# The attention pass's step loop is fully unrolled: one body covers all 32 steps and `run` emits them straight through

A Trainium2 kernel in raw Bass, reviewed for correctness before it was run.

## The reference

~~~python
import numpy as np
import jax
import jax.numpy as jnp
def _softmax(x, axis=-1):
    return jax.nn.softmax(x, axis=axis)
def _gelu(x):
    return jax.nn.gelu(x, approximate=True)
def _silu(x):
    return jax.nn.silu(x)
def _sigmoid(x):
    return jax.nn.sigmoid(x)
def _layernorm(x, axis=-1, eps=1e-05):
    m = jnp.mean(x, axis=axis, keepdims=True)
    v = jnp.var(x, axis=axis, keepdims=True)
    return (x - m) / jnp.sqrt(v + eps)
def _scatter_add(tgt, idx, src, axis=0):
    return tgt.at[idx].add(src)
def _segment_sum(src, seg, n):
    return jax.ops.segment_sum(src, seg, n)
kernel_name = 'mk_pixart_seq_d2_seqx_r2_ecfdef'
def setup_inputs(seed: int=0):
    np.random.seed(seed)
    _w = jnp.asarray
    def _rec_inputs():
        import jax
        import jax.numpy as jnp
        _rk = jax.random.key(seed)
        x = -0.0003929 + 0.9999 * jax.random.normal(jax.random.fold_in(_rk, 1), (2, 2048, 512), jnp.float32)
        _lenS = 2048 - jax.random.randint(jax.random.fold_in(_rk, 7), (2,), 0, max(1, 2048 // 4) + 1, jnp.int32)
        _lenS2 = 77 - jax.random.randint(jax.random.fold_in(_rk, 8), (2,), 0, max(1, 77 // 4) + 1, jnp.int32)
        _ctx_1024P = jax.random.normal(jax.random.fold_in(_rk, 11), (2, 16, 512), jnp.float32)
        _ctx_1024c = jax.random.dirichlet(jax.random.fold_in(_rk, 511), 0.3 * jnp.ones((16,), jnp.float32), (2, 77))
        _ctx_1024t = jnp.einsum('bsk,bkd->bsd', _ctx_1024c, _ctx_1024P)
        _ctx_1024t = _ctx_1024t * jax.lax.rsqrt(jnp.mean(jnp.square(_ctx_1024t)) + 1e-12) * 0.953939
        ctx_1024 = -1.39393e-06 + 0.999914 * (_ctx_1024t + 0.3 * jax.random.normal(jax.random.fold_in(_rk, 611), (2, 77, 512), jnp.float32))
        cond_1024 = -0.00920427 + 1.00102 * jax.random.normal(jax.random.fold_in(_rk, 12), (2, 512), jnp.float32)
        return (x, ctx_1024, cond_1024)
    x, ctx_1024, cond_1024 = _rec_inputs()
    def _L0_xcond_setup():
        import jax, jax.numpy as jnp
        import numpy as np
        EPS = 1e-05
        def _ada_ln(x, c, W_ss, b_ss):
            mu = jnp.mean(x, axis=-1, keepdims=True)
            var = jnp.mean((x - mu) ** 2, axis=-1, keepdims=True)
            h = (x - mu) / jnp.sqrt(var + EPS)
            ss = jax.nn.silu(c) @ W_ss + b_ss
            scale, bias = jnp.split(ss, 2, axis=-1)
            return (1.0 + scale)[:, None, :] * h + bias[:, None, :]
        key = jax.random.key(seed)
        ks = jax.random.split(key, 12)
        B, Lq, Lkv, H = (8, 1024, 256, 512)
        s = 0.02
        return {'x_q': jax.random.normal(ks[0], (B, Lq, H), jnp.float32), 'x_kv': jax.random.normal(ks[1], (B, Lkv, H), jnp.float32), 't_vec': jax.random.normal(ks[2], (B, H), jnp.float32), 'Wq': jax.random.normal(ks[3], (H, H), jnp.float32) * s, 'bq': jnp.zeros((H,), jnp.float32), 'Wkv': jax.random.normal(ks[4], (H, 2 * H), jnp.float32) * s, 'bkv': jnp.zeros((2 * H,), jnp.float32), 'Wp': jax.random.normal(ks[5], (H, H), jnp.float32) * s, 'bp': jnp.zeros((H,), jnp.float32), 'Wss_q': jax.random.normal(ks[6], (H, 2 * H), jnp.float32) * s, 'bss_q': jnp.zeros((2 * H,), jnp.float32), 'Wss_kv': jax.random.normal(ks[7], (H, 2 * H), jnp.float32) * s, 'bss_kv': jnp.zeros((2 * H,), jnp.float32)}
    _L0_xcond_all = _L0_xcond_setup()
    _L0_xcond_in = {k: v for k, v in _L0_xcond_all.items() if k in ('Wq', 'bq', 'Wkv', 'bkv', 'Wp', 'bp', 'Wss_q', 'bss_q', 'Wss_kv', 'bss_kv')}
    del _L0_xcond_all
    def _L1_xcond_setup():
        import jax, jax.numpy as jnp
        import numpy as np
        EPS = 1e-06
        H = 16
        def layer_norm(x, gamma=None, beta=None):
            x32 = x.astype(jnp.float32)
            mu = jnp.mean(x32, axis=-1, keepdims=True)
            var = jnp.var(x32, axis=-1, keepdims=True)
            y = (x32 - mu) * jax.lax.rsqrt(var + EPS)
            if gamma is not None:
                y = y * gamma + beta
            return y.astype(x.dtype)
        def mha(q, k, v):
            B, Nq, C = q.shape
            d = C // H
            qh = q.reshape(B, Nq, H, d)
            kh = k.reshape(B, k.shape[1], H, d)
            vh = v.reshape(B, v.shape[1], H, d)
            scores = jnp.einsum('bqhd,bkhd->bhqk', qh, kh) / jnp.sqrt(jnp.asarray(d, q.dtype))
            attn = jax.nn.softmax(scores, axis=-1)
            out = jnp.einsum('bhqk,bkhd->bqhd', attn, vh)
            return out.reshape(B, Nq, C)
        key = jax.random.key(seed)
        ks = jax.random.split(key, 24)
        B, N, C, M, Cc = (4, 1024, 512, 512, 512)
        hid = 4 * C
        s = 0.02
        return {'x': jax.random.normal(ks[0], (B, N, C), jnp.float32), 'mod': jax.random.normal(ks[1], (B, C), jnp.float32), 'context': jax.random.normal(ks[2], (B, M, Cc), jnp.float32), 'ada_w': jax.random.normal(ks[3], (C, 6 * C), jnp.float32) * s, 'ada_b': jnp.zeros((6 * C,), jnp.float32), 'qkv_w': jax.random.normal(ks[4], (C, 3 * C), jnp.float32) * s, 'qkv_b': jnp.zeros((3 * C,), jnp.float32), 'self_o_w': jax.random.normal(ks[5], (C, C), jnp.float32) * s, 'self_o_b': jnp.zeros((C,), jnp.float32), 'norm2_g': jnp.ones((C,), jnp.float32), 'norm2_b': jnp.zeros((C,), jnp.float32), 'q_w': jax.random.normal(ks[6], (C, C), jnp.float32) * s, 'q_b': jnp.zeros((C,), jnp.float32), 'kv_w': jax.random.normal(ks[7], (Cc, 2 * C), jnp.float32) * s, 'kv_b': jnp.zeros((2 * C,), jnp.float32), 'cross_o_w': jax.random.normal(ks[8], (C, C), jnp.float32) * s, 'cross_o_b': jnp.zeros((C,), jnp.float32), 'mlp_w1': jax.random.normal(ks[9], (C, hid), jnp.float32) * s, 'mlp_b1': jnp.zeros((hid,), jnp.float32), 'mlp_w2': jax.random.normal(ks[10], (hid, C), jnp.float32) * s, 'mlp_b2': jnp.zeros((C,), jnp.float32)}
    _L1_xcond_all = _L1_xcond_setup()
    _L1_xcond_in = {k: v for k, v in _L1_xcond_all.items() if k in ('ada_w', 'ada_b', 'qkv_w', 'qkv_b', 'self_o_w', 'self_o_b', 'norm2_g', 'norm2_b', 'q_w', 'q_b', 'kv_w', 'kv_b', 'cross_o_w', 'cross_o_b', 'mlp_w1', 'mlp_b1', 'mlp_w2', 'mlp_b2')}
    del _L1_xcond_all
    return {'x': x, 'ctx_1024': ctx_1024, 'cond_1024': cond_1024, 'L0_xcond_Wq': _L0_xcond_in['Wq'], 'L0_xcond_bq': _L0_xcond_in['bq'], 'L0_xcond_Wkv': _L0_xcond_in['Wkv'], 'L0_xcond_bkv': _L0_xcond_in['bkv'], 'L0_xcond_Wp': _L0_xcond_in['Wp'], 'L0_xcond_bp': _L0_xcond_in['bp'], 'L0_xcond_Wss_q': _L0_xcond_in['Wss_q'], 'L0_xcond_bss_q': _L0_xcond_in['bss_q'], 'L0_xcond_Wss_kv': _L0_xcond_in['Wss_kv'], 'L0_xcond_bss_kv': _L0_xcond_in['bss_kv'], 'L1_xcond_ada_w': _L1_xcond_in['ada_w'], 'L1_xcond_ada_b': _L1_xcond_in['ada_b'], 'L1_xcond_qkv_w': _L1_xcond_in['qkv_w'], 'L1_xcond_qkv_b': _L1_xcond_in['qkv_b'], 'L1_xcond_self_o_w': _L1_xcond_in['self_o_w'], 'L1_xcond_self_o_b': _L1_xcond_in['self_o_b'], 'L1_xcond_norm2_g': _L1_xcond_in['norm2_g'], 'L1_xcond_norm2_b': _L1_xcond_in['norm2_b'], 'L1_xcond_q_w': _L1_xcond_in['q_w'], 'L1_xcond_q_b': _L1_xcond_in['q_b'], 'L1_xcond_kv_w': _L1_xcond_in['kv_w'], 'L1_xcond_kv_b': _L1_xcond_in['kv_b'], 'L1_xcond_cross_o_w': _L1_xcond_in['cross_o_w'], 'L1_xcond_cross_o_b': _L1_xcond_in['cross_o_b'], 'L1_xcond_mlp_w1': _L1_xcond_in['mlp_w1'], 'L1_xcond_mlp_b1': _L1_xcond_in['mlp_b1'], 'L1_xcond_mlp_w2': _L1_xcond_in['mlp_w2'], 'L1_xcond_mlp_b2': _L1_xcond_in['mlp_b2']}
def reference(x, ctx_1024, cond_1024, L0_xcond_Wq, L0_xcond_bq, L0_xcond_Wkv, L0_xcond_bkv, L0_xcond_Wp, L0_xcond_bp, L0_xcond_Wss_q, L0_xcond_bss_q, L0_xcond_Wss_kv, L0_xcond_bss_kv, L1_xcond_ada_w, L1_xcond_ada_b, L1_xcond_qkv_w, L1_xcond_qkv_b, L1_xcond_self_o_w, L1_xcond_self_o_b, L1_xcond_norm2_g, L1_xcond_norm2_b, L1_xcond_q_w, L1_xcond_q_b, L1_xcond_kv_w, L1_xcond_kv_b, L1_xcond_cross_o_w, L1_xcond_cross_o_b, L1_xcond_mlp_w1, L1_xcond_mlp_b1, L1_xcond_mlp_w2, L1_xcond_mlp_b2):
    import jax
    import jax.numpy as jnp
    def _L0_xcond_ref(x_q, x_kv, t_vec, Wq, bq, Wkv, bkv, Wp, bp, Wss_q, bss_q, Wss_kv, bss_kv):
        import jax, jax.numpy as jnp
        import numpy as np
        EPS = 1e-05
        def _ada_ln(x, c, W_ss, b_ss):
            mu = jnp.mean(x, axis=-1, keepdims=True)
            var = jnp.mean((x - mu) ** 2, axis=-1, keepdims=True)
            h = (x - mu) / jnp.sqrt(var + EPS)
            ss = jax.nn.silu(c) @ W_ss + b_ss
            scale, bias = jnp.split(ss, 2, axis=-1)
            return (1.0 + scale)[:, None, :] * h + bias[:, None, :]
        B, Lq, H = x_q.shape
        Lkv = x_kv.shape[1]
        nh = 16
        dh = H // nh
        xq = _ada_ln(x_q, t_vec, Wss_q, bss_q)
        xkv = _ada_ln(x_kv, t_vec, Wss_kv, bss_kv)
        q = (xq @ Wq + bq).reshape(B, Lq, nh, dh)
        kv = (xkv @ Wkv + bkv).reshape(B, Lkv, 2, nh, dh)
        k = kv[:, :, 0]
        v = kv[:, :, 1]
        scores = jnp.einsum('bqhd,bkhd->bhqk', q, k) / jnp.sqrt(jnp.float32(dh))
        attn = jax.nn.softmax(scores, axis=-1)
        out = jnp.einsum('bhqk,bkhd->bqhd', attn, v).reshape(B, Lq, H)
        return x_q + (out @ Wp + bp)
    def _L1_xcond_ref(x, mod, context, ada_w, ada_b, qkv_w, qkv_b, self_o_w, self_o_b, norm2_g, norm2_b, q_w, q_b, kv_w, kv_b, cross_o_w, cross_o_b, mlp_w1, mlp_b1, mlp_w2, mlp_b2):
        import jax, jax.numpy as jnp
        import numpy as np
        EPS = 1e-06
        H = 16
        def layer_norm(x, gamma=None, beta=None):
            x32 = x.astype(jnp.float32)
            mu = jnp.mean(x32, axis=-1, keepdims=True)
            var = jnp.var(x32, axis=-1, keepdims=True)
            y = (x32 - mu) * jax.lax.rsqrt(var + EPS)
            if gamma is not None:
                y = y * gamma + beta
            return y.astype(x.dtype)
        def mha(q, k, v):
            B, Nq, C = q.shape
            d = C // H
            qh = q.reshape(B, Nq, H, d)
            kh = k.reshape(B, k.shape[1], H, d)
            vh = v.reshape(B, v.shape[1], H, d)
            scores = jnp.einsum('bqhd,bkhd->bhqk', qh, kh) / jnp.sqrt(jnp.asarray(d, q.dtype))
            attn = jax.nn.softmax(scores, axis=-1)
            out = jnp.einsum('bhqk,bkhd->bqhd', attn, vh)
            return out.reshape(B, Nq, C)
        C = x.shape[-1]
        m = jax.nn.silu(mod) @ ada_w + ada_b
        shift_msa, scale_msa, gate_msa, shift_mlp, scale_mlp, gate_mlp = [c[:, None, :] for c in jnp.split(m, 6, axis=-1)]
        h = layer_norm(x)
        h = h * (1.0 + scale_msa) + shift_msa
        qkv = h @ qkv_w + qkv_b
        q, k, v = jnp.split(qkv, 3, axis=-1)
        h = mha(q, k, v) @ self_o_w + self_o_b
        x = x + h * gate_msa
        h = layer_norm(x, norm2_g, norm2_b)
        q = h @ q_w + q_b
        kv = context @ kv_w + kv_b
        k, v = jnp.split(kv, 2, axis=-1)
        h = mha(q, k, v) @ cross_o_w + cross_o_b
        x = x + h
        h = layer_norm(x)
        h = h * (1.0 + scale_mlp) + shift_mlp
        h = jax.nn.gelu(h @ mlp_w1 + mlp_b1) @ mlp_w2 + mlp_b2
        x = x + h * gate_mlp
        return x
    x = _L0_xcond_ref(x, ctx_1024, cond_1024, L0_xcond_Wq, L0_xcond_bq, L0_xcond_Wkv, L0_xcond_bkv, L0_xcond_Wp, L0_xcond_bp, L0_xcond_Wss_q, L0_xcond_bss_q, L0_xcond_Wss_kv, L0_xcond_bss_kv)
    x = _L1_xcond_ref(x, cond_1024, ctx_1024, L1_xcond_ada_w, L1_xcond_ada_b, L1_xcond_qkv_w, L1_xcond_qkv_b, L1_xcond_self_o_w, L1_xcond_self_o_b, L1_xcond_norm2_g, L1_xcond_norm2_b, L1_xcond_q_w, L1_xcond_q_b, L1_xcond_kv_w, L1_xcond_kv_b, L1_xcond_cross_o_w, L1_xcond_cross_o_b, L1_xcond_mlp_w1, L1_xcond_mlp_b1, L1_xcond_mlp_w2, L1_xcond_mlp_b2)
    return x
_drawn_inputs = setup_inputs
def setup_inputs(seed=0):
    import zlib
    import numpy as np
    out = dict(_drawn_inputs(seed))
    spreads = {'L0_xcond_bq': (0.0, 2.0),
     'L0_xcond_bkv': (0.0, 0.1),
     'L0_xcond_bp': (0.0, 0.1),
     'L0_xcond_bss_q': (0.0, 0.8),
     'L0_xcond_bss_kv': (0.0, 0.343),
     'L1_xcond_ada_b': (0.0, 0.1),
     'L1_xcond_qkv_b': (0.0, 0.606),
     'L1_xcond_self_o_b': (0.0, 0.28),
     'L1_xcond_norm2_g': (1.0, 0.6),
     'L1_xcond_norm2_b': (0.0, 0.8),
     'L1_xcond_q_b': (0.0, 2.0),
     'L1_xcond_kv_b': (0.0, 0.1),
     'L1_xcond_cross_o_b': (0.0, 0.1),
     'L1_xcond_mlp_b1': (0.0, 0.545),
     'L1_xcond_mlp_b2': (0.0, 0.276)}
    factors = {'L0_xcond_Wq': 6.137, 'L0_xcond_Wss_q': 8.0, 'L1_xcond_qkv_w': 2.687, 'L1_xcond_q_w': 6.68}
    for name, (base, spread) in spreads.items():
        noise = np.random.default_rng([zlib.crc32(name.encode()), seed]).standard_normal(out[name].shape)
        drawn = base * np.exp(spread * noise) if base else spread * noise
        out[name] = jnp.asarray(drawn.astype(out[name].dtype))
    for name, factor in factors.items():
        out[name] = (out[name] * factor).astype(out[name].dtype)
    return out
~~~

## The kernel before

This version passed the check below.

Parts that the change does not touch are left out, as marked.

~~~python
from contextlib import ExitStack
import numpy as np
import concourse.bass as bass
from concourse import mybir
F32 = mybir.dt.float32
F32R = mybir.dt.float32r
ALU = mybir.AluOpType
ACT = mybir.ActivationFunctionType
AX = mybir.AxisListType
P = 128
B, T, C = 2, 2048, 512
S = 77
HEADS, DH = 16, 32
HID = 4 * C
KT = C // P
HT = HID // P
W = 512
CHUNKS = T // W
TT = W // P
GH = P // DH
GROUPS = HEADS // GH
SCALE = DH ** -0.5
PARTS = [(0, 0), (0, 1), (1, 0)]
DMA = 16
MODS = (2 + 2 + 6 + 1) * KT
# ... lines 26 to 29 left out
class Weights:
    def __init__(self, nc, ctx, name, shape):
        self.raw = ctx.enter_context(nc.sbuf_tensor(name, [P] + shape, F32))
# ... lines 33 to 36 left out
def conditioning(nc, d, mod, gates, kv, preload):
    NS, NA = 2 * C // P, 6 * C // P
    with nc.cleanup_on_exit(), ExitStack() as ctx:
        sb = lambda n, s, t=F32: ctx.enter_context(nc.sbuf_tensor("cn_" + n, s, t))
        sem = lambda n: nc.alloc_semaphore("cn_" + n)
        ps = ctx.enter_context(nc.psum_tensor("cn_ps", [P, 8, W], F32))
# ... lines 43 to 75 left out
        SMALL = 15
        GROUPS_OF_MODS = [(0, [0, 1, 2, 3]), (4, [0, 1, 2, 3]), (8, [0, 1])]
        @block.sync
        def _(sp):
            with nc.allow_non_contiguous_dma(reason="short vectors, once"):
                for b in range(B):
                    sp.dma_start(cond[:, :, b], column(d["cond_1024"][b])).then_inc(small_in, DMA)
# ... lines 83 to 113 left out
        def _(pe):
# ... lines 115 to 124 left out
            def mod_rows(group, bank):
                first, chunks = GROUPS_OF_MODS[group]
                for t in range(KT):
                    for x in chunks:
                        c = first + x
                        w = wss[:, c // 2, t, c % 2 * C:(c % 2 + 1) * C] if c < 4 else ada[:, t, (c - 4) * C:(c - 3) * C]
                        mm = pe.matmul(ps[x * DH:(x + 1) * DH, bank, :], act_pad[:, t], w, start=(t == 0), stop=(t == KT - 1),
# ... lines 132 to 185 left out
        def _(dve):
# ... lines 187 to 209 left out
            def add_bias(group, bank):
                first, chunks = GROUPS_OF_MODS[group]
                n = len(chunks)
                dve.wait_ge(mods_done, group + 1)
                for t in range(KT):
                    by_chunk = lambda ap: ap[:, first * KT:(first + n) * KT].rearrange("p (x t) b -> p t x b", t=KT)[:, t]
                    ins = dve.tensor_tensor(by_chunk(mod), ps[:, bank, t * P:t * P + n * DH].rearrange("p (x r) -> p x r", r=DH)[:, :, 0:B],
                                            by_chunk(bias[:].unsqueeze(2).to_broadcast([P, 2 * NS + NA, B])), ALU.add)
# ... lines 218 to 250 left out
class Split:
    def __init__(self, nc, ctx, name, shape):
        self.hi = ctx.enter_context(nc.sbuf_tensor(name + "_hi", [P] + shape, F32R))
        self.raw = ctx.enter_context(nc.sbuf_tensor(name, [P] + shape, F32))
        self.lo = nc.alloc_sbuf_tensor_at(name + "_lo", [P] + shape, F32R, offset=nc.sbuf_base - 4 * int(np.prod(shape)))
def cross_pass(nc, d, name, x_in, x_out, own, k_in, v_in, q_mid, norm_q, norm_u, q_bias, b_out, u_out, raw, preload):
    N = B * CHUNKS
    G = GROUPS
    UNITS = GROUPS * TT
    KE = S + 1
    NW = raw.raw.shape[1]
    W_Q, W_O = NW - 2, NW - 1
    XR = 3
    HR = GH
    UR = 4 if own is None else 3
    place = lambda n: (n // CHUNKS, n % CHUNKS)
    has = lambda n: 0 <= n < N
    SLOTS = range(-2, N + 3)
    if own is None:
        PROJECTIONS = (("out", -1, 0), ("out", -1, 1), ("out", -1, 2), ("out", -1, 3), ("query", 1, 0), ("query", 1, 1), ("query", 1, 2), ("query", 1, 3))
        TURNS = ((2, -2, 2), (2, -2, 3), (1, 1, 0), (1, 1, 1), (1, 1, 2), (1, 1, 3), (2, -1, 0), (2, -1, 1))
    else:
        PROJECTIONS = (("own", 1, 1), ("own", 1, 2), ("own", 1, 3), ("out", -1, 0), ("out", -1, 1), ("out", -1, 2), ("out", -1, 3), ("query", 1, 0), ("query", 1, 1), ("query", 1, 2), ("query", 1, 3), ("own", 2, 0))
        TURNS = ((2, -2, 2), (2, -2, 3), (1, 1, 0), (1, 1, 1), (1, 1, 2), (1, 1, 3), (2, -1, 0), (2, -1, 1))
# ... lines 275 to 278 left out
    with nc.cleanup_on_exit(), ExitStack() as ctx:
        sb = lambda n, s, t=F32: ctx.enter_context(nc.sbuf_tensor(f"{name}_{n}", s, t))
        sem = lambda n: nc.alloc_semaphore(f"{name}_{n}")
        sm = ctx.enter_context(nc.psum_tensor(name + "_sm", [P, 2, W], F32))
        tr = ctx.enter_context(nc.psum_tensor(name + "_tr", [P, 2, W], F32))
        acc = ctx.enter_context(nc.psum_tensor(name + "_acc", [P, W], F32))
        pp = ctx.enter_context(nc.psum_tensor(name + "_pp", [P, 2, W], F32))
        pt = ctx.enter_context(nc.psum_tensor(name + "_pt", [P, W], F32))
# ... lines 287 to 339 left out
        def _(sp):
# ... lines 341 to 433 left out
            load_x(0)
            with nc.allow_non_contiguous_dma(reason="short vectors, once"):
                for dst, src in small:
                    sp.dma_start(dst, src).then_inc(small_in, DMA)
# ... lines 438 to 977 left out
        def _(dve):
# ... lines 979 to 1027 left out
            def refine(which, n):
                k = which - 1
                eps = (norm_q if which == 1 else norm_u)[0]
                steps = 4 if which == 1 else 3
                step = steps * n
                dve.wait_ge(root_done[k], n + 1)
                dve.tensor_tensor(rs[:, k], rt[:, k], rt[:, k], ALU.mult).then_inc(rs_step[k], 1)
                dve.wait_ge(rs_step[k], step + 1)
                dve.scalar_tensor_tensor(out=rs[:, k], in0=mv[:, k, :, 1], scalar=eps, in1=rs[:, k], op0=ALU.add, op1=ALU.mult).then_inc(rs_step[k], 1)
                dve.wait_ge(rs_step[k], step + 2)
                dve.tensor_scalar(rs[:, k], rs[:, k], -0.5, 1.5, ALU.mult, ALU.add).then_inc(rs_step[k], 1)
                dve.wait_ge(rs_step[k], step + 3)
                last = dve.tensor_tensor(rs[:, k], rs[:, k], rt[:, k], ALU.mult)
                if which == 1:
                    last.then_inc(rs_step[k], 1)
                    dve.wait_ge(rs_step[k], step + 4)
                    last = dve.scalar_tensor_tensor(out=shift_x[:], in0=mv[:, k, :, 0], scalar=-1.0, in1=rs[:, k], op0=ALU.mult, op1=ALU.mult)
                last.then_inc(rs_done[k], 1)
# ... lines 1046 to 1321 left out
                    if has(m - 1):
                        shares(m - 1, 2)
                    if has(m):
                        rest(1, m, 1)
                        rest(1, m, 2)
                        rest(1, m, 3)
                    if has(m - 2):
                        normalise(m - 2, 0)
                        normalise(m - 2, 1)
                        normalise(m - 2, 2)
                        normalise(m - 2, 3)
                    if has(m + 1):
                        own_rest(m + 1, 0)
                        own_rest(m + 1, 1)
                        own_rest(m + 1, 2)
                        own_rest(m + 1, 3)
                    if has(m - 1):
                        shares(m - 1, 3)
                    if has(m + 1):
                        add_own_row(m + 1)
                    if has(m - 2):
                        rest(2, m - 2, 0)
                        rest(2, m - 2, 1)
                    if has(m):
                        shares(m, 0)
                    if has(m - 2):
                        rest(2, m - 2, 2)
                        rest(2, m - 2, 3)
                    if has(m):
                        shares(m, 1)
                    if has(m + 1):
                        add_row(m + 1)
            pool.wait_ge(small_in, DMA * len(small))
            if own is not None:
                pool.tensor_tensor(brow[:], brow[:], grow[:], ALU.mult).then_inc(rows_done, 1)
                pool.wait_ge(rows_done, 1)
            for m in SLOTS:
                slot(m)
def dense_pass(nc, d, name, u_in, heads, values, raw):
    N = B * CHUNKS
    NM = KT * len(heads)
    TILES = NM + TT
    RING = 4
    place = lambda n: (n // CHUNKS, n % CHUNKS)
    with nc.cleanup_on_exit(), ExitStack() as ctx:
        sb = lambda n, s, t=F32: ctx.enter_context(nc.sbuf_tensor(f"{name}_{n}", s, t))
        sem = lambda n: nc.alloc_semaphore(f"{name}_{n}")
        pp = ctx.enter_context(nc.psum_tensor(name + "_pp", [P, RING, W], F32))
        w_part_hi = sb("w", [P, len(heads) + 1, KT, C], F32R)
        us = sb("us", [P, 2, 2, KT, W], F32R)
        out = sb("out", [P, RING, 2, W], F32R)
        vout = sb("vout", [P, 2, C])
        pbias = sb("pbias", [P, NM])
        vrow = sb("vrow", [P, C])
        small_in, w_hi, w_lo = sem("small_in"), sem("w_hi"), sem("w_lo")
        u_loaded = [sem("u_loaded0"), sem("u_loaded1")]
        done, hi_done, freed = sem("done"), sem("hi_done"), sem("freed")
        out_stored = [sem(f"out_stored{r}") for r in range(RING)]
        v_stored = [sem("v_stored0"), sem("v_stored1")]
        block = ctx.enter_context(nc.Block())
        @block.sync
        def _(sp):
            def load_u(n):
                b, i = place(n)
                if n >= 2:
                    sp.wait_ge(done, (n - 1) * TILES)
                for part in range(2):
                    sp.dma_start(us[:, n % 2, part].bitcast(F32), u_in[part, b, :, i * W:(i + 1) * W].rearrange("(t p) w -> p t w", p=P)
                                 ).then_inc(u_loaded[n % 2], DMA)
            load_u(0)
            with nc.allow_non_contiguous_dma(reason="short vectors, once"):
                for h, (bias, _) in enumerate(heads):
                    sp.dma_start(pbias[:, h * KT:(h + 1) * KT], column(bias)).then_inc(small_in, DMA)
                sp.dma_start(vrow[:], values[0].partition_broadcast(P)).then_inc(small_in, DMA)
            load_u(1)
            for n in range(N):
                b, i = place(n)
                for t in range(TILES):
                    sp.wait_ge(freed, n * TILES + t + 1)
                    if t < NM:
                        sp.dma_start(heads[t // KT][1][:, b, t % KT * P:(t % KT + 1) * P, i * W:(i + 1) * W].rearrange("s p w -> p s w"),
                                     out[:, t % RING].bitcast(F32)).then_inc(out_stored[t % RING], DMA)
                    else:
                        sp.dma_start(values[1][b, i * W + (t - NM) * P:i * W + (t - NM + 1) * P], vout[:, t % 2]).then_inc(v_stored[t % 2], DMA)
                if n + 2 < N:
                    load_u(n + 2)
            for r in range(RING):
                sp.wait_ge(out_stored[r], DMA * (N * NM // RING))
            for r in range(2):
                sp.wait_ge(v_stored[r], DMA * (N * TT // 2))
        @block.tensor
        def _(pe):
            w = lambda k, part: raw.lo[:, k] if part else w_part_hi[:, k]
            for n in range(N):
                pe.wait_ge(u_loaded[n % 2], 2 * DMA * (n // 2 + 1))
                for t in range(TILES):
                    number = n * TILES + t
                    if n == 0 and t % KT == 0:
                        pe.wait_ge(w_lo, t // KT + 1)
                    if number >= RING:
                        pe.wait_ge(freed, number - RING + 1)
                    for k in range(KT):
                        for s, (pm, pw) in enumerate(PARTS):
                            weight = w(t // KT, pw)[:, k]
                            if t < NM:
                                lhs, rhs = weight[:, t % KT * P:(t % KT + 1) * P], us[:, n % 2, pm, k]
                            else:
                                lhs, rhs = us[:, n % 2, pm, k, (t - NM) * P:(t - NM + 1) * P], weight
                            mm = pe.matmul(pp[:, number % RING], lhs, rhs, start=(k == 0 and s == 0), stop=(k == KT - 1 and s == 2))
                    mm.then_inc(done, 1)
        @block.scalar
        def _(act):
            for k in range(len(heads) + 1):
                act.activation(w_part_hi[:, k], raw.raw[:, k], ACT.Copy).then_inc(w_hi, 1)
            act.wait_ge(small_in, DMA * (len(heads) + 1))
            for n in range(N):
                for t in range(NM):
                    act.wait_ge(done, n * TILES + t + 1)
                    if n * NM + t >= RING:
                        act.wait_ge(out_stored[t % RING], DMA * ((n * NM + t) // RING))
                    act.activation(out[:, t % RING, 0], pp[:, (n * TILES + t) % RING], ACT.Identity, bias=pbias[:, t:t + 1]).then_inc(hi_done, 1)
        @block.vector
        def _(dve):
            for k in range(len(heads) + 1):
                dve.wait_ge(w_hi, k + 1)
                dve.tensor_tensor(raw.lo[:, k], raw.raw[:, k], w_part_hi[:, k].bitcast(F32), ALU.subtract).then_inc(w_lo, 1)
            dve.wait_ge(small_in, DMA * (len(heads) + 1))
            for n in range(N):
                for t in range(TILES):
                    bank = pp[:, (n * TILES + t) % RING]
                    if t < NM:
                        dve.wait_ge(hi_done, n * NM + t + 1)
                        dve.scalar_tensor_tensor(out=out[:, t % RING, 1], in0=bank, scalar=pbias[:, t:t + 1],
                                                 in1=out[:, t % RING, 0].bitcast(F32), op0=ALU.add, op1=ALU.subtract).then_inc(freed, 1)
                    else:
                        dve.wait_ge(done, n * TILES + t + 1)
                        if n * TT + t - NM >= 2:
                            dve.wait_ge(v_stored[t % 2], DMA * ((n * TT + t - NM) // 2))
                        dve.tensor_tensor(vout[:, t % 2], bank, vrow[:], ALU.add).then_inc(freed, 1)
def attention(nc, d, name, q_in, k_in, v_in, o_out, keys, preload):
    NKT = -(-keys // P)
    KR = keys // NKT
    KC = -(-keys // W)
    KW = keys // KC
    KE = KW + KW % 2
    if KC > 1:
        UNITS = [(h, [qt], kc) for h in range(GH) for qt in range(TT) for kc in range(KC)]
    else:
        UNITS = [(h, list(range(TT)), 0) for h in range(GH)]
    U = len(UNITS)
    QR = 4
    ER = 4
    POOLED = [t for t in range(NKT - 2) if t % 3 != 2] if NKT > 2 else []
    ADDS = max(len(POOLED) - 1, 0)
    STEPS = B * GROUPS * CHUNKS
    BODY = 2 * CHUNKS
    TURN_KT = max(NKT - 3, 0)
    TURN = GH * (TURN_KT + 1)
    HEAD = 14 if NKT > 1 else U
    TILES = GH * NKT + 1
    RING = 3
    LATE = 1 if NKT > 1 else 2
    DIVIDE_AT = (6, 8, 32) if NKT > 1 else range(4)
    SETUP = 2 + KW % 2
    with nc.cleanup_on_exit(), ExitStack() as ctx:
        sb = lambda n, s, t=F32: ctx.enter_context(nc.sbuf_tensor(f"{name}_{n}", s, t))
        sem = lambda n: nc.alloc_semaphore(f"{name}_{n}")
        sm = ctx.enter_context(nc.psum_tensor(name + "_sm", [P, RING, W], F32))
        st = ctx.enter_context(nc.psum_tensor(name + "_st", [P, RING, W], F32))
        acc = ctx.enter_context(nc.psum_tensor(name + "_acc", [P, 2, W], F32))
        ident = sb("ident", [P, P])
        mask = sb("mask", [P, GH])
        ones = sb("ones", [P, DH])
        q = sb("q", [P, QR, GH, W], F32R)
        k = sb("k", [P, 2, GH, KC * KE], F32R)
        v = sb("v", [P, 2, NKT, P])
        e = sb("e", [P, ER, GH, W])
        if POOLED:
            esum = sb("esum", [P, GH, W])
        peak = sb("peak", [P, U])
        top = sb("top", [P, GH * TT])
        neg_hi = sb("neg_hi", [P, GH * TT], F32R)
        neg = sb("neg", [P, TT, P])
        rows = sb("rows", [P, 2, W])
        sums = sb("sums", [P, 2, 2, W])
        den_t = sb("den_t", [P, W])
        inv = sb("inv", [P, W // DH])
        inv_b = sb("inv_b", [P, W])
        inv_t = sb("inv_t", [P, 2, W])
        o = sb("o", [P, 2, W])
        small_in, set_up, act_set_up, pool_set_up = sem("small_in"), sem("set_up"), sem("act_set_up"), sem("pool_set_up")
        q_loaded = [sem(f"q_loaded{r}") for r in range(QR)]
        rows_ready = [sem(f"rows_ready{r}") for r in range(QR)]
        k_loaded, v_loaded = [sem("k_loaded0"), sem("k_loaded1")], [sem("v_loaded0"), sem("v_loaded1")]
        unit_done, unit_read = sem("unit_done"), sem("unit_read")
        top_done, neg_done, neg_ready = sem("top_done"), sem("neg_done"), sem("neg_ready")
        score_done, score_read, tile_used, e_added = sem("score_done"), sem("score_read"), sem("tile_used"), sem("e_added")
        divided, acc_read, scaled, spread = sem("divided"), sem("acc_read"), sem("scaled"), sem("spread")
        DIVIDES = 3 if NKT > 1 else 4
        o_stored = [sem("o_stored0"), sem("o_stored1")]
        passed, preloaded = sem("passed"), sem("preloaded")
        block = ctx.enter_context(nc.Block())
        def exists(i, j):
            return not isinstance(i, int) or 0 <= BODY * i + j < STEPS
        def place(kt, h):
            return GH * kt + h + (GH * kt + h >= TURN)
        def number(i, j, p):
            return (BODY * i + j) * TILES + p + (p < TURN or exists(i, j + 1))
        def turned(i, j):
            return number(i, j - 1, TURN) if j else 0
        def bank_free(engine, i, j, p):
            near = p < 2 or (TURN < p <= TURN + RING and not exists(i, j + 1))
            engine.wait_ge(score_read, number(i, j, p) + near)
        def bank_of_unit(j, u):
            return (j % BODY + u) % RING
        def units_of_step(i, j):
            units = [(j + 1, u) for u in range(HEAD, U)] + [(j + 2, u) for u in range(HEAD)]
            return [(m, u) for m, u in units if exists(i, m)]
        def run(engine, step, first, late):
            for j in range(first):
                step(0, j)
            with engine.Fori(0, STEPS // BODY - 1) as i:
                for j in range(first, BODY + first):
                    step(i, j)
            for j in range(first, BODY + late):
                step(STEPS // BODY - 1, j)
        @block.sync
        def _(sp):
            for dst, src in ((ident[:], d["ident"]), (mask[:], d["mask"])):
                sp.dma_start(dst, src).then_inc(small_in, DMA)
            for s in o_stored:
                sp.sem_inc(s, DMA)
            def load_q(i, j):
                for row, part in enumerate((0, 0, 1)):
                    src = q_in[part].rearrange("b (g h r) t -> (b g) r h t", g=GROUPS, h=GH)
                    sp.dma_start(q[row * DH:(row + 1) * DH, j % QR].bitcast(F32),
                                 src[2 * i + j // CHUNKS, :, :, j % CHUNKS * W:(j % CHUNKS + 1) * W]
                                 ).then_inc(q_loaded[j % QR], DMA)
            def load_k(i, g):
                for row, part in enumerate((0, 1, 0)):
                    src = k_in[part].rearrange("b (g h r) t -> (b g) r h t", g=GROUPS, h=GH)
                    sp.dma_start(k[row * DH:(row + 1) * DH, g % 2, :, 0:keys].bitcast(F32),
                                 src[2 * i + g]).then_inc(k_loaded[g % 2], DMA)
            def load_v(i, g):
                sp.dma_start(v[0:KR, g % 2], v_in[(i + g // 2) // 2, :, bass.ds(((i + g // 2) % 2 * 2 + g % 2) * P, P)].rearrange("(t p) c -> p t c", p=KR)
                             ).then_inc(v_loaded[g % 2], DMA)
            def spread_rows(i, j):
                sp.wait_ge(score_read, turned(i, j) + 3)
                sp.dma_start(q[3 * DH:P, j % QR].bitcast(F32), rows[3 * DH:P, j % 2].unsqueeze(1).to_broadcast([DH, GH, W])
                             ).then_inc(rows_ready[j % QR], DMA)
            def store_o(i, j):
                sp.wait_ge(scaled, BODY * i + j + 3)
                sp.sem_inc(passed, 1)
                dst = o_out.rearrange("b (g p) t -> (b g) p t", p=P)
                sp.dma_start(dst[2 * i + j // CHUNKS, :, j % CHUNKS * W:(j % CHUNKS + 1) * W],
                             o[:, j % 2]).then_inc(o_stored[j % 2], DMA)
            def step(i, j):
                if exists(i, j - 1) and exists(i, j + QR - 1):
                    sp.wait_ge(score_done, (BODY * i + j) * TILES + 1)
                    sp.sem_inc(passed, 1)
                if exists(i, j + QR - 1):
                    load_q(i, j + QR - 1)
                if j % CHUNKS == 0 and exists(i, j + CHUNKS):
                    load_k(i, j // CHUNKS + 1)
                    if exists(i, j - 1):
                        sp.wait_ge(tile_used, (BODY * i + j) * NKT + ER)
                        sp.sem_inc(passed, 1)
                    load_v(i, j // CHUNKS + 1)
                if exists(i, j - LATE - 1):
                    store_o(i, j - LATE - 1)
                if exists(i, j + 1):
                    spread_rows(i, j + 1)
                if isinstance(i, int) and i > 0 and 0 <= j - (BODY - QR) < len(preload):
                    sp.dma_start(*preload[j - (BODY - QR)]).then_inc(preloaded, DMA)
            load_q(0, 0)
            load_k(0, 0)
            load_v(0, 0)
            for j in range(1, QR - 1):
                load_q(0, j)
            spread_rows(0, 0)
            run(sp, step, LATE + 1, LATE + 1)
            for s in o_stored:
                sp.wait_ge(s, DMA * (STEPS // 2 + 1))
            sp.wait_ge(preloaded, DMA * len(preload))
        @block.tensor
        def _(pe):
            def score_unit(i, j, u):
                n, g = BODY * i + j, j // CHUNKS
                h, tiles, kc = UNITS[u]
                if u == 0:
                    pe.wait_ge(q_loaded[j % QR], 3 * DMA * (BODY // QR * i + j // QR + 1))
                    if j % CHUNKS == 0:
                        pe.wait_ge(k_loaded[g % 2], 3 * DMA * (i + g // 2 + 1))
                pe.wait_ge(unit_read, n * U + u + (j % BODY == 0 and u < 2))
                for x, qt in enumerate(tiles):
                    mm = pe.matmul(sm[:, bank_of_unit(j, u), x * KE:(x + 1) * KE], q[0:3 * DH, j % QR, h, qt * P:(qt + 1) * P],
                                   k[0:3 * DH, g % 2, h, kc * KE:(kc + 1) * KE], start=True, stop=True)
                mm.then_inc(unit_done, 1)
            def turn_peaks(i, j):
                pe.wait_ge(neg_ready, 2 * (BODY * i + j + 1))
                if j:
                    bank_free(pe, i, j - 1, TURN)
                for qt in range(TT):
                    mm = pe.transpose(st[:, TURN % RING if j else 0, qt * P:(qt + 1) * P], neg[:, qt], ident[:])
                mm.then_inc(score_done, 1)
            def score_tile(i, j, kt, h):
                g = j // CHUNKS
                if kt == 0 and h == 0:
                    pe.wait_ge(rows_ready[j % QR], DMA * (BODY // QR * i + j // QR + 1))
                    if j % CHUNKS == 0:
                        pe.wait_ge(act_set_up, 1)
                        pe.wait_ge(pool_set_up, 1)
                bank_free(pe, i, j, place(kt, h))
                pe.matmul(st[0:KR, place(kt, h) % RING], k[:, g % 2, h, kt * P:kt * P + KR],
                          q[:, j % QR, h], start=True, stop=True).then_inc(score_done, 1)
            def weigh(i, j, kt):
                n, g = BODY * i + j, j // CHUNKS
                if kt == 0:
                    pe.wait_ge(acc_read, n + 1)
                    if j % CHUNKS == 0:
                        pe.wait_ge(v_loaded[g % 2], DMA * (i + g // 2 + 1))
                pe.wait_ge(score_read, number(i, j, place(kt, GH - 1)) + 3)
                for h in range(GH):
                    rows = slice(h * DH, (h + 1) * DH)
                    mm = pe.matmul(acc[rows, 0], v[0:KR, g % 2, kt, rows], e[0:KR, (j * NKT + kt) % ER, h],
                                   start=(kt == 0), stop=(kt == NKT - 1), tile_position=(0, h * DH))
                if kt in POOLED:
                    mm.then_inc(tile_used, 1)
            def add_up(i, j, kt):
                if kt in POOLED:
                    return
                first = min(t for t in range(NKT) if t not in POOLED)
                operands = [e[0:KR, (j * NKT + kt) % ER]]
                if POOLED and kt == NKT - 1:
                    pe.wait_ge(e_added, (BODY * i + j + 1) * ADDS)
                    operands.append(esum)
                for x, operand in enumerate(operands):
                    for h in range(GH):
                        mm = pe.matmul(acc[h * DH:(h + 1) * DH, 1], ones[0:KR], operand[:, h], start=(kt == first),
                                       stop=(kt == NKT - 1 and x == len(operands) - 1), tile_position=(0, h * DH))
                mm.then_inc(tile_used, 1)
            def step(i, j):
                turn = exists(i, j + 1)
                units = units_of_step(i, j)
                given, scores = 0, 0
                if NKT == 1 and exists(i, j - 1):
                    weigh_tiles(i, j - 1, [0])
                for kt in range(NKT):
                    for h in range(GH):
                        if exists(i, j):
                            score_tile(i, j, kt, h)
                        scores += 1
                        while given < len(units) and given * GH * NKT < scores * U:
                            score_unit(i, *units[given])
                            given += 1
                        if NKT > 1 and h == 1:
                            if kt == 0 and exists(i, j - 1):
                                weigh_tiles(i, j - 1, [NKT - 1])
                            if kt > 0 and exists(i, j):
                                weigh_tiles(i, j, [kt - 1])
                    if kt == TURN_KT and turn:
                        turn_peaks(i, j + 1)
                for m, u in units[given:]:
                    score_unit(i, m, u)
            def weigh_tiles(i, j, tiles):
                for kt in tiles:
                    weigh(i, j, kt)
                    add_up(i, j, kt)
            pe.sem_inc(tile_used, ER)
            pe.wait_ge(small_in, 2 * DMA)
            pe.wait_ge(set_up, SETUP)
            for u in range(U):
                score_unit(0, 0, u)
            turn_peaks(0, 0)
            for u in range(HEAD):
                score_unit(0, 1, u)
            run(pe, step, LATE, 1)
        @block.scalar
        def _(act):
            def take_rows(i, j):
                if exists(i, j - 2):
# ... lines 1703 to 1720 left out
            def fetch_sums(i, j):
# ... lines 1722 to 1724 left out
                act.activation(sums[:, j % 2], acc[:], ACT.Copy).then_inc(acc_read, 1)
            def step(i, j):
                if NKT == 1 and exists(i, j - 1):
                    fetch_sums(i, j - 1)
# ... lines 1729 to 1741 left out
            take_rows(0, 0)
            run(act, step, LATE, 1)
        @block.vector
        def _(dve):
# ... lines 1746 to 1768 left out
            def divide(i, j, part):
# ... lines 1770 to 1784 left out
                ins.then_inc(divided, 1)
            def step(i, j):
                units = units_of_step(i, j)
                for x in range(U):
# ... lines 1789 to 1801 left out
            for m, u in [(0, u) for u in range(U)] + [(1, u) for u in range(HEAD)]:
                peak_of_unit(0, m, u)
                if u == U - 1:
                    minus_peaks(0, m)
            run(dve, step, LATE, LATE)
        @block.gpsimd
        def _(pool):
# ... lines 1809 to 1816 left out
            def scale(i, j):
# ... lines 1818 to 1820 left out
                pool.tensor_tensor(o[:, j % 2], sums[:, j % 2, 0], inv_t[:, j % 2], ALU.mult).then_inc(scaled, 1)
            def step(i, j):
                if POOLED and exists(i, j):
                    for x in range(1, 6):
# ... lines 1825 to 1832 left out
            pool.tensor_copy(k[3 * DH:P, 1], mask[3 * DH:P].unsqueeze(2).to_broadcast([DH, GH, KC * KE])).then_inc(pool_set_up, 1)
            run(pool, step, LATE, LATE)
def mlp(nc, d, u_in, x_in, gate, out):
    with nc.cleanup_on_exit(), ExitStack() as ctx:
        raw1 = Weights(nc, ctx, "mlp_raw1", [KT, HID])
        raw2 = Weights(nc, ctx, "mlp_raw2", [HT, C])
        sb = lambda n, s, t=F32: ctx.enter_context(nc.sbuf_tensor("mlp_" + n, s, t))
        sem = lambda n: nc.alloc_semaphore("mlp_" + n)
        ph = ctx.enter_context(nc.psum_tensor("mlp_ph", [P, 4, W], F32))
        py = ctx.enter_context(nc.psum_tensor("mlp_py", [P, TT, W], F32))
# ... lines 1843 to 1866 left out
        NP = len(pieces)
        raw_in = [sem(f"raw_in{k}") for k in range(NP)]
        SMALL = 1 + 2 * B
        @block.sync
        def _(sp):
            sp.sem_inc(stored, DMA)
            def load_small():
                with nc.allow_non_contiguous_dma(reason="a short vector, once"):
                    sp.dma_start(b1[:], column(d["L1_xcond_mlp_b1"])).then_inc(small_in, DMA)
                for b in range(B):
                    sp.dma_start(brow[:, b], d["L1_xcond_mlp_b2"].partition_broadcast(P)).then_inc(small_in, DMA)
                    sp.dma_start(grow[:, b], gate[b].partition_broadcast(P)).then_inc(small_in, DMA)
            def load_u(i, b, first=False):
                if not first:
                    sp.wait_ge(used, (2 * i + b - 1) * HT + 2)
                    sp.sem_inc(passed, 1)
# ... lines 1883 to 1899 left out
            for k in range(2, NP):
                load_weights(k)
            with sp.Fori(0, CHUNKS - 1) as i:
                for b in range(B):
                    chunk(i, b, 3)
# ... lines 1905 to 1908 left out
        def _(pe):
# ... lines 1910 to 1937 left out
            pe.sem_inc(used, 2)
            with pe.Fori(0, CHUNKS) as i:
                for b in range(B):
                    for m in range(HT + 1):
# ... lines 1942 to 1946 left out
        def _(act):
# ... lines 1948 to 1952 left out
            act.activation(pieces[1][0], pieces[1][2], ACT.Copy).then_inc(w_hi, 1)
            with act.Fori(0, CHUNKS) as i:
                for b in range(B):
                    n = 2 * i + b
# ... lines 1957 to 1961 left out
        def _(dve):
# ... lines 1963 to 1966 left out
            dve.wait_ge(small_in, DMA * SMALL)
            with dve.Fori(0, CHUNKS) as i:
                for b in range(B):
                    n = 2 * i + b
# ... lines 1971 to 1983 left out
        def _(pool):
# ... lines 1985 to 1991 left out
            pool.wait_ge(rows_done, 1)
            with pool.Fori(0, CHUNKS) as i:
                for b in range(B):
                    pool.wait_ge(x_loaded, DMA * (2 * i + b + 1))
                    pool.tensor_tensor(x[:], x[:], brow[:, b].unsqueeze(1).to_broadcast([P, TT, C]), ALU.add).then_inc(biased, 1)
def build(nc, d, out):
    def dram(name, shape, t=F32):
        return nc.dram_tensor("s_" + name, shape, t, kind="Internal").ap()
# ... lines 2000 to 2010 left out
    with nc.sbuf_tensor("mod", [P, MODS, B], F32) as mod:
        def vector_of(tile):
            return lambda b, t: mod[:, tile + t, b:b + 1]
        with ExitStack() as ctx:
            raw_qkv, load_qkv = raw_weights(ctx, "raw_qkv", *[w("L1_xcond_qkv_w", c) for c in range(3)])
            with ExitStack() as inner:
                raw, load = raw_weights(inner, "raw_p1", d["L0_xcond_Wq"], d["L0_xcond_Wp"])
                conditioning(nc, d, mod, gates, kv, load)
                cross_pass(nc, d, "p1", d["x"], x1, None, kv[0][0], kv[0][1], q, (1e-5, vector_of(0), vector_of(4)),
                           (1e-6, vector_of(20), vector_of(16)), d["L0_xcond_bq"], d["L0_xcond_bp"], u, raw, load_qkv)
            dense_pass(nc, d, "p2", u, [(vec("L1_xcond_qkv_b", 0), q), (vec("L1_xcond_qkv_b", 1), k)], (vec("L1_xcond_qkv_b", 2), v), raw_qkv)
        with ExitStack() as ctx:
            raw, load = raw_weights(ctx, "raw_p3", d["L1_xcond_self_o_w"], d["L1_xcond_q_w"], d["L1_xcond_cross_o_w"])
            attention(nc, d, "a2", q, k, v, o, T, load)
# ... lines 2025 to 2028 left out
def kernel(**inputs):
    import concourse.bacc as bacc
    from concourse.bass_utils import run_bass_kernel_spmd
    nc = bacc.Bacc("TRN2", target_bir_lowering=False, num_devices=1)
# ... lines 2033 to 2037 left out
    d = {k[3:]: nc.dram_tensor(k, a.shape, mybir.dt.from_np(a.dtype), kind="ExternalInput").ap() for k, a in arrays.items()}
    out = nc.dram_tensor("out", (B, T, C), F32, kind="ExternalOutput").ap()
# ... lines 2040 to 2043 left out
~~~

## The change

The attention pass walks `STEPS` steps of batch, head group and query chunk on every engine. Earlier it did so with a hardware loop whose body held eight steps, plus a peeled prologue and tail. This version sets `BODY = STEPS` and lets `run` emit every step with `i = 0`, so addresses and wait values become constants, loop edges vanish, and the PSUM ring no longer restarts every eight steps. The step functions of all five engines keep their text.

~~~diff
--- before.py
+++ after.py
@@ -1473,9 +1473,9 @@
     ER = 4
     POOLED = [t for t in range(NKT - 2) if t % 3 != 2] if NKT > 2 else []
     ADDS = max(len(POOLED) - 1, 0)
     STEPS = B * GROUPS * CHUNKS
-    BODY = 2 * CHUNKS
+    BODY = STEPS
     TURN_KT = max(NKT - 3, 0)
     TURN = GH * (TURN_KT + 1)
     HEAD = 14 if NKT > 1 else U
     TILES = GH * NKT + 1
@@ -1537,15 +1537,10 @@
         def units_of_step(i, j):
             units = [(j + 1, u) for u in range(HEAD, U)] + [(j + 2, u) for u in range(HEAD)]
             return [(m, u) for m, u in units if exists(i, m)]
         def run(engine, step, first, late):
-            for j in range(first):
+            for j in range(STEPS + late):
                 step(0, j)
-            with engine.Fori(0, STEPS // BODY - 1) as i:
-                for j in range(first, BODY + first):
-                    step(i, j)
-            for j in range(first, BODY + late):
-                step(STEPS // BODY - 1, j)
         @block.sync
         def _(sp):
             for dst, src in ((ident[:], d["ident"]), (mask[:], d["mask"])):
                 sp.dma_start(dst, src).then_inc(small_in, DMA)
~~~

## The check

The check is the build for the chip, then a run in the instruction-level simulator with its race detector on. The run must end, and the outputs must be finite and agree with the reference within bounds. The ways it can end:

A. it passes
B. a data race: two accesses to the same memory (SBUF, PSUM or DRAM) that nothing orders, a PSUM bank conflict among them
C. a semaphore race: a wait that different increments can meet, or an increment or clear that is not ordered with a wait and can change what the wait sees
D. deadlock or hang: instructions wait on each other for ever, whether the build finds the cycle, the simulator stops, or the run times out
E. NaN or inf turns up in an output or on the way
F. wrong values: finite, but they differ from the reference by more than the check allows
G. a read of memory that was never written or still holds another tile's data, or an access out of bounds
H. the build refuses the kernel: no space, an operand or instruction that the hardware rules do not allow, or a check of the builder such as low-precision accumulation
I. the chip stops the program with an error

## The review, before the run

**Numbers.** `STEPS` = 2·4·4 = 32, so `BODY` goes from 8 to 32. For pass `a2`, `keys` = 2048, giving `NKT` = 16, `KC` = 4, `U` = 64, `TILES` = 65 and `LATE` = 1. The old `run` ended with `step(STEPS // BODY - 1, j)`, that is `i = 3`, a Python int. The new one only ever calls `step(0, j)`.

**Range of steps.** The old schedule covered global steps 0 to 31 + late. `range(STEPS + late)` covers the same, so the drain of stores and final weighs stays. `exists(0, j)` is now exact at every step and gives the same answers at the end as `exists(3, j)` did.

**Loads.**
- `load_q` indexes `src[2 * i + j // CHUNKS]`, at most 7 of 8.
- `load_k` takes `g` up to 7 into `src[2 * i + g]`.
- `load_v` with g = 7 gives batch 1 and column block 3. All are in bounds.
- The waits match: `3 * DMA * (BODY // QR * i + j // QR + 1)` becomes `3 * DMA * (j // 4 + 1)`, and K and V use `g // 2 + 1`, one load per parity per two groups.

**PSUM score ring `sm`.** `bank_of_unit` is `(j % BODY + u) % RING`. Since 64 % 3 = 1, the bank is the running unit number mod 3 across all 32 steps. The old jump at each eighth step is gone. The extra term `(j % BODY == 0 and u < 2)` now applies only at step 0, which already ran with those values. The visible writer and the consumer's unit order use one numbering.

**PSUM ring `st`.** `number`, `turned` and `bank_free` depend on `BODY * i + j`, which is the same global step. The last step's missing turn is handled by `exists(i, j + 1)`, now at j = 31, formerly i = 3, j = 7.

**Other buffers.** `e` uses `(j * NKT + kt) % ER`. `rows`, `o` and `sums` use `j % 2`. Both 8 and 32 are multiples of these ring sizes, so slots are unchanged. The final `o_stored` wait, `DMA * (STEPS // 2 + 1)`, matches one seed plus 16 stores per slot. Numerics and dtypes are untouched.

**Preload, the place that deserves the least trust.** The sync engine also fetches the next pass's weights inside `step`:

`if isinstance(i, int) and i > 0 and 0 <= j - (BODY - QR) < len(preload):`

The condition `i > 0` used to separate the peeled tail (`i = 3`) from the prologue (`i = 0`). With eight steps per body the tail had j from 2 to 9, so j = 4, 5, 6 issued the DMAs. Now `i` is 0 in every call. The window j = 28, 29, 30 is reached, but `i > 0` is false, so no preload DMA is ever emitted.

After `run`, the sync engine still executes:

`sp.wait_ge(preloaded, DMA * len(preload))`

The call is `attention(nc, d, "a2", q, k, v, o, T, load)`, where `load` comes from `raw_weights(ctx, "raw_p3", ...)` over three matrices. The list is not empty; with one DMA per matrix the wait is for 48. The only visible increment of `preloaded` is the `.then_inc(preloaded, DMA)` on the skipped line. The semaphore stays at 0 and the sync engine waits for ever.

The other engines can finish their streams, because nothing in their visible code waits on `preloaded`. The block cannot end while sync is stuck, so the next pass never reads the unloaded `raw_p3` weights. That rules out an uninitialised read or wrong values as the first symptom.

**Build size.** Unrolling gives several thousand PE instructions. Wait values reach about 2,080, the same counts the loop reached at run time. Nothing visible suggests a refusal.

Chances: A 2%, B 1%, C 2%, D 90%, E 0%, F 1%, G 2%, H 2%, I 0%.
Forecast: D

## The result

The version deadlocked.

~~~text
DeadlockException: Deadlock detected!
simulate(): machine quiescent with 5 timeline(s) still parked — deadlock:
  core 0 I-31662: parked on SemWait { wait: SyncWait { sync_type: semaphore, id: 132, ant_name: Some("a2_preloaded"), wait_mode: sem_ge_imm, wait_value: Some(48), wait_reg: None }, receive_overhead_ns: 0 }
  core 0 I-31668: parked on SemWait { wait: SyncWait { sync_type: semaphore, id: 97, ant_name: Some("barrier_Pool_Activation_PE_DVE_SP_release"), wait_mode: sem_ge_imm, wait_value: Some(1), wait_reg: None }, receive_overhead_ns: 4 }
  core 0 I-31670: parked on SemWait { wait: SyncWait { sync_type: semaphore, id: 97, ant_name: Some("barrier_Pool_Activation_PE_DVE_SP_release"), wait_mode: sem_ge_imm, wait_value: Some(1), wait_reg: None }, receive_overhead_ns: 12 }
  core 0 I-31672: parked on SemWait { wait: SyncWait { sync_type: semaphore, id: 97, ant_name: Some("barrier_Pool_Activation_PE_DVE_SP_release"), wait_mode: sem_ge_imm, wait_value: Some(1), wait_reg: None }, receive_overhead_ns: 11 }
  core 0 I-31676: parked on SemWait { wait: SyncWait { sync_type: semaphore, id: 96, ant_name: Some("barrier_Pool_Activation_PE_DVE_SP_gather"), wait_mode: sem_ge_imm, wait_value: Some(4), wait_reg: None }, receive_overhead_ns: 8 }
  The program has branches, so an instruction said to be still to come may never run.
  Core 0: SP is stuck at I-31662 (UnconditionalBranch, just after kernel.py:1571): a2_preloaded (Sem132) is 0 and must be >= 48. Nothing found on this core adds to it under that name.
  Core 0: DVE is stuck at I-31672 (EventSemaphore, just after kernel.py:1779): barrier_Pool_Activation_PE_DVE_SP_release (Sem97) is 0 and must be >= 1. PL I-31677 (EventSemaphore, just before kernel.py:1486) would add 4, but comes 1 instruction after I-31676, where PL is stuck; 5 more instructions would add to it.
  Core 0: PE is stuck at I-31670 (EventSemaphore, just after kernel.py:1655): barrier_Pool_Activation_PE_DVE_SP_release (Sem97) is 0 and must be >= 1. PL I-31677 (EventSemaphore, just before kernel.py:1486) would add 4, but comes 1 instruction after I-31676, where PL is stuck; 5 more instructions would add to it.
  Core 0: ACT is stuck at I-31668 (EventSemaphore, just after kernel.py:1714): barrier_Pool_Activation_PE_DVE_SP_release (Sem97) is 0 and must be >= 1. PL I-31677 (EventSemaphore, just before kernel.py:1486) would add 4, but comes 1 instruction after I-31676, where PL is stuck; 5 more instructions would add to it.
  ... the rest is left out
~~~

## The repair

A later version passed the same check. Against the failing version:

~~~diff
--- before.py
+++ after.py
@@ -1580,19 +1580,19 @@
                     load_k(i, j // CHUNKS + 1)
                     if exists(i, j - 1):
                         sp.wait_ge(tile_used, (BODY * i + j) * NKT + ER)
                         sp.sem_inc(passed, 1)
                     load_v(i, j // CHUNKS + 1)
                 if exists(i, j - LATE - 1):
                     store_o(i, j - LATE - 1)
                 if exists(i, j + 1):
                     spread_rows(i, j + 1)
-                if isinstance(i, int) and i > 0 and 0 <= j - (BODY - QR) < len(preload):
+                if 0 <= j - (BODY - QR) < len(preload):
                     sp.dma_start(*preload[j - (BODY - QR)]).then_inc(preloaded, DMA)
             load_q(0, 0)
             load_k(0, 0)
             load_v(0, 0)
             for j in range(1, QR - 1):
                 load_q(0, j)
             spread_rows(0, 0)
             run(sp, step, LATE + 1, LATE + 1)
             for s in o_stored:
~~~

## Why

**The fault.** Two parts of the sync engine's program in `attention` disagree after the change. The issue is guarded by `if isinstance(i, int) and i > 0 and 0 <= j - (BODY - QR) < len(preload):`. The collection is unconditional: `sp.wait_ge(preloaded, DMA * len(preload))`, the last line of that program.

**Before the change.** `STEPS` is 2 · 4 · 4 = 32 and `BODY` was 8. The peeled tail ran `step(STEPS // BODY - 1, j)`, so `i` was the int 3. For sync, with `first` and `late` both 2, j went from 2 to 9. `BODY - QR` was 4, so with three entries in `preload` the DMAs went out at j = 4, 5 and 6. Loop trips were excluded by `isinstance`. The peeled front had only j = 0 and 1, below the window.

**After it.** `run` contains only `step(0, j)`, with j from 0 to 33 on sync. The window moves to j = 28, 29 and 30 and is reached, but `i > 0` is false on every call. The guard is evaluated in Python while the program is emitted, so no preload DMA of this pass exists in the program at all. `preloaded` stays at 0.

**How the message arises.** The tool shows SP waiting for `a2_preloaded`: "is 0 and must be >= 48", and "Nothing found on this core adds to it under that name." The value 48 is 16 times three entries, which confirms that `preload` is not empty.

In code order, the issuing line stands earlier in the same engine's program than the wait. No other engine holds anything back. This is a wait whose increments were never emitted, not a cycle.

The other four entries follow from it. PE, ACT and DVE wait for the barrier's release semaphore to reach 1. Pool waits for the gather semaphore to reach 4, and Pool's next instruction would add 4 to the release. That SP is the missing arrival is read from the five names in the barrier and from SP being parked elsewhere; the printed text does not state it.

**The repair.** One line changes. With `isinstance(i, int) and i > 0` gone, the guard is the window alone, which is true at j = 28, 29 and 30 exactly once each. Three DMAs of 16 give 48, and the wait is met.

This cures the fault rather than silencing the check. The wait is kept, and the transfers in `preload` are issued again; they come from `raw_weights(ctx, "raw_p3", ...)`, so they carry the weights of a later pass. Deleting the wait instead would have removed this deadlock while leaving those weights unloaded (not run).

The rest of the repair's diff is context. `BODY = STEPS` and the straight `run` are not altered by the repair, and that version passed, so the unrolling itself is sound by this check.

The shortened guard depends on the unrolled `run`. If the old hardware loop were restored, the window would also hold in loop trips, where `i` is not an int, and the same transfers would be emitted there too (not run).

**Not settled.** Nothing shows whether the unrolled version is faster.

## On a chip

The wait for 48 on a semaphore that nothing increments would not end on a chip either, so the kernel would hang; this rests on the code, and the Trainium skill's page "Debugging Trainium Hangs" lists unsatisfiable semaphore waits among the usual causes of a kernel-level hang. No chip run is shown.

## The review in hindsight

The forecast and the cause were both right. The deciding step was asking of each use of `i` whether the single remaining call `step(0, j)` still satisfied it: "Now `i` is 0 in every call. The window j = 28, 29, 30 is reached, but `i > 0` is false, so no preload DMA is ever emitted." It then found the unconditional wait and predicted the value 48 and the semaphore at 0, both of which the tool printed. It also said that the other engines would finish their streams, which fits their being parked at a barrier.

One small flaw: it says `i > 0` "used to separate the peeled tail (`i = 3`) from the prologue (`i = 0`)". In the old code sync's prologue ran only j = 0 and 1, and the window began at j = 4, so the window already excluded the prologue. The term was redundant there and became harmful only when `i` could no longer exceed 0. The forecast does not depend on this.

## What to carry to other kernels

When a loop is unrolled or its trip count collapses to one, search the step functions for every condition on the loop index, such as `i > 0` or `isinstance(i, int)`, and evaluate each with the values the new driver passes. Here the step number `BODY * i + j` kept its value for each step, but a condition on `i` alone can change its truth. For each semaphore, count the increments actually emitted and compare them with the final wait, above all where the increment is conditional and the wait is not.
